# A change to a kernel

A Trainium2 kernel in raw Bass. Each change is traced through the code before it is run; then its result is given, and at the end why.

## The inputs

From the reference program:

~~~python
kernel_name = 'mk_seq_postln_d1_jaxref_r8_0fd8a5'
~~~

The reference program's inputs, by name, type and shape:

~~~text
L0_attn_x: float32 [32, 256, 128]
L0_attn_Ws: float32 [16, 128]
L0_attn_bs: float32 [16]
L0_attn_Wi: float32 [16, 128]
L0_attn_bi: float32 [16]
L0_attn_Wo: float32 [128, 16]
L0_attn_bo: float32 [128]
L0_attn_Wg: float32 [128, 128]
L0_attn_bg: float32 [128]
L0_attn_ln_w: float32 [128]
L0_attn_ln_b: float32 [128]
L0_attn_A: float32 [16, 16]
L0_ffn_gate_w: float32 [8, 128]
L0_ffn_gate_b: float32 [8]
L0_ffn_w1: float32 [8, 128, 176]
L0_ffn_b1: float32 [8, 176]
L0_ffn_w3: float32 [8, 128, 176]
L0_ffn_b3: float32 [8, 176]
L0_ffn_w2: float32 [8, 176, 128]
L0_ffn_b2: float32 [8, 128]
L0_ffn_sw1: float32 [128, 176]
L0_ffn_sb1: float32 [176]
L0_ffn_sw3: float32 [128, 176]
L0_ffn_sb3: float32 [176]
L0_ffn_sw2: float32 [176, 128]
L0_ffn_sb2: float32 [128]
~~~

## The kernel

This version passes the check below. Parts that the changes do not touch are left out, as marked.

~~~python
import concourse.bass as bass
from concourse import mybir
from contextlib import ExitStack
def rnn_gate_moe_block(nc, x, Ws, bs, Wi, bi, Wo, bo, Wg, bg, ln_w, ln_b, A,
                       gate_w, gate_b, w1, b1, w3, b3, w2, b2, sw1, sb1, sw3, sb3, sw2, sb2, out):
    fp32, bf16, int32 = mybir.dt.float32, mybir.dt.bfloat16, mybir.dt.int32
    ALU, ACT, AX = mybir.AluOpType, mybir.ActivationFunctionType, mybir.AxisListType
    B, S, D = x.shape
    N = A.shape[0]
    E, _, H = w1.shape
    P = 128
    STEPS = 16
    TOK = B * STEPS
    Q = TOK // P
    TILES = S // STEPS
# ... lines 16 to 19 left out
    CHUNKS = (16,)
    FIRST = [sum(CHUNKS[:c]) for c in range(len(CHUNKS))]
    LAST = [FIRST[c] + CHUNKS[c] - 1 for c in range(len(CHUNKS))]
    PAGE, HALF = 2 * P, 2
    PAGES = [(2 * TOK * t + E * (PAGE - 1)) // PAGE for t in CHUNKS]
    STRIDE = [TOK * t + PAGE for t in CHUNKS]
    ROW = D + 2
    DEST, GAIN = D, D + 1
    SLOTS_OUT = 2 * TOK * TILES
    W1A, W3A, WB, W2A, W2B, WIDE = 0, P, 2 * P, 3 * P, 4 * P, 5 * P
    BIAS = WB + REST
    REST3 = 64
    ONE, LARGE = 64, 64.0
# ... lines 33 to 39 stand in the diff
                 mid_norm1=25, second=26, x1T=26, x1T_out=27, logits=28, logits_out=28, shared=30),
        15: dict(AT, og=17, ogT=18, x1=18, mid_stats=19, mid_root0=20, mid_root1=20, mid_root2=21, mid_root3=21, mid_norm0=22,
                 mid_norm1=23, second=23, x1T=24, x1T_out=25, logits=26, logits_out=26, shared=28)}
    GROUPS = [(0, 1), (2, 3), (4, 5), (6, 7), (8, 9), (10, 11), (12, 13), (14,), (15,)]
    ROUTE = dict(top=43, tanh=44, exp=47, score=48, best=50, take=52, choose=54, rank=58, place=61, weigh=64, count=64, table=65, scatter=64)
    ROUTE_LATE = {
        13: dict(top=38, tanh=39, exp=40, score=41, best=42, take=43, choose=44, rank=46, place=48, weigh=49, count=49, table=50, scatter=49),
        14: dict(top=34, tanh=34, exp=35, score=36, best=37, take=38, choose=38, rank=39, place=40, weigh=41, count=41, table=42, scatter=41),
        15: dict(top=27, tanh=27, exp=28, score=29, best=30, take=31, choose=31, rank=32, place=32, weigh=33, count=33, table=34, scatter=33)}
# ... lines 49 to 62 stand in the diff
    def event(what, n, after=0):
        found = [k for k in range(TILES) if at(what, k) == n - after]
        return found[0] if found else None
    def group(what, n):
        found = [b for b in range(len(GROUPS)) if routed(what, b) == n]
        return found[0] if found else None
    def group_of(k):
        return next(b for b, tiles in enumerate(GROUPS) if k in tiles)
    def chunk_of(k):
        return max(c for c in range(len(CHUNKS)) if FIRST[c] <= k)
    def closes(b):
        return GROUPS[b][-1] in LAST
    def lay_out_units():
        start = {}
        for k in range(TILES - 1):
# ... lines 78 to 92 stand in the diff
    SHARED_UNIT = {unit[2:4]: u for u, unit in enumerate(UNITS) if unit[1] == "shared"}
    UNIT_OF_PAGE = {unit[2]: u for u, unit in enumerate(UNITS) if unit[1] == "page"}
    BASE_PAGE = [sum(PAGES[:c]) for c in range(len(CHUNKS))]
    HELD = [(at("x1T", k), at("x1T_out", k) + 1) for k in range(TILES)]
# ... lines 97 to 152 left out
                n = max(n, SLOT[UNIT_OF_PAGE[j - NX]]["send"])
            LOAD_AT.append(max(n, LOAD_AT[-1]) if LOAD_AT else n)
    SUM_AT = {}
# ... lines 156 to 162 stand in the diff
    def summed(n, after):
        return SUM_SLOT.get(n - after)
    BEGIN, END = -48, max(SUM_AT.values()) + 14
    def scatters(n):
        found = []
        for b, tiles in enumerate(GROUPS):
# ... lines 169 to 174 left out
    ov = out.rearrange("b (k tq q) d -> k b tq (q d)", tq=STEPS // Q, q=Q)
    with ExitStack() as ctx:
        def sb(name, shape, dt=fp32):
            return ctx.enter_context(nc.sbuf_tensor(name, shape, dt))
        def pb(name, shape=(P, TOK)):
            return ctx.enter_context(nc.psum_tensor(name, list(shape), fp32))
        def sem(name):
            return ctx.enter_context(nc.semaphore(name))
        xs = [nc.dram_tensor(f"xs{c}", (E * STRIDE[c] + PAGE, ROW), fp32).ap() for c in range(len(CHUNKS))]
        ys = nc.dram_tensor("ys", (SLOTS_OUT + PAGE, D), fp32).ap()
        packed = nc.dram_tensor("packed", (E, P, WIDE), fp32).ap()
        ident = sb("ident", [P, P])
# ... lines 187 to 196 left out
        pad = sb("pad", [P, HALF, ROW])
# ... lines 198 to 205 left out
        wsiT, woT, wgT, aT = sb("wsiT", [D, P]), sb("woT", [P, D]), sb("wgT", [D, D]), sb("aT", [P, P])
# ... lines 207 to 212 left out
        xt = [sb(f"xt{i}", [P, Q, D]) for i in range(NT)]
        xn = sb("xn", [P, Q, D])
        xnT = [sb(f"xnT{i}", [D, TOK]) for i in range(2)]
# ... lines 216 to 218 left out
        x1r = [sb(f"x1r{i}", [P, Q, D]) for i in range(2)]
        x1 = sb("x1", [P, NE * 2 * Q, ROW])
        x1T = [[sb(f"x1T{h}_{i}", [D, PAGE]) for i in range(n)] for h, n in enumerate((NS, TILES))]
        yb = [sb(f"yb{k}", [P, Q, D]) for k in range(TILES)]
        NORMS = {"in": 2, "mid": 2, "out": 3}
        stats = {w: [sb(f"stats_{w}{i}", [P, Q, 6]) for i in range(NORMS[w])] for w in NORMS}
        mv = {w: [sb(f"mv_{w}{i}", [P, Q, 2]) for i in range(NORMS[w])] for w in NORMS}
        ve = {w: [sb(f"ve_{w}{i}", [P, Q]) for i in range(NORMS[w])] for w in NORMS}
        rstd = {w: [sb(f"rstd_{w}{i}", [P, Q]) for i in range(NORMS[w])] for w in NORMS}
# ... lines 228 to 246 left out
        page_expert = [sb(f"page_expert{c}", [1, PAGES[c]], int32) for c in range(len(CHUNKS))]
        page_first = [sb(f"page_first{c}", [1, PAGES[c]], int32) for c in range(len(CHUNKS))]
        page_end = [sb(f"page_end{c}", [1, E], int32) for c in range(len(CHUNKS))]
        xp = [sb(f"xp{i}", [P, HALF, ROW]) for i in range(NX)]
        t3a, t3b = [sb(f"t3a{i}", [P, PAGE]) for i in range(2)], [sb(f"t3b{i}", [REST, PAGE]) for i in range(2)]
        z, hid = [sb(f"z{i}", [P, 2 * PAGE]) for i in range(2)], [sb(f"hid{i}", [P, 2 * PAGE]) for i in range(NH)]
# ... lines 253 to 263 stand in the diff
        biases_ready, packed_stored = sem("biases_ready"), sem("packed_stored")
        id_made, const_made, pool_step, consts_ready = sem("id_made"), sem("const_made"), sem("pool_step"), sem("consts_ready")
        setup_dve, setup_tr = sem("setup_dve"), sem("setup_tr")
        state_weights_ready, out_weights_ready = sem("state_weights_ready"), sem("out_weights_ready")
        x_loaded = [sem(f"x_loaded{i}") for i in range(NT)]
        bn_done = {w: sem(f"bn_done_{w}") for w in ("in", "mid", "out")}
        ve_ready = {w: sem(f"ve_ready_{w}") for w in ("in", "mid", "out")}
        mv_ready = {w: sem(f"mv_ready_{w}") for w in ("in", "mid", "out")}
        pool_r, root_step = {w: sem(f"pool_r_{w}") for w in ("in", "out")}, sem("root_step")
        shift_ready = {w: sem(f"shift_ready_{w}") for w in ("in", "mid", "out")}
        normed = {w: sem(f"normed_{w}") for w in ("in", "mid", "out")}
        xnT_ps, xnT_ready, gate_ps, gate_ready = sem("xnT_ps"), sem("xnT_ready"), sem("gate_ps"), sem("gate_ready")
        h_ps, h_ready, ho_ps, og_ready, ogT_ps = sem("h_ps"), sem("h_ready"), sem("ho_ps"), sem("og_ready"), sem("ogT_ps")
        v_ready, second_copied = sem("v_ready"), [sem(f"second_copied{i}") for i in range(NE)]
        half_kept = [sem(f"half_kept{i}") for i in range(NE)]
        x1T_ps, x1T_ready = sem("x1T_ps"), sem("x1T_ready")
        lg_ps, lg_ready, route_step, th_ready = sem("lg_ps"), sem("lg_ready"), sem("route_step"), sem("th_ready")
        held_ready, rank_ps, place_ready, gain_ready = sem("held_ready"), sem("rank_ps"), sem("place_ready"), sem("gain_ready")
        count_ps, table_step, table_ready = sem("count_ps"), sem("table_step"), sem("table_ready")
        dest_made, pad_made, pad_stored = sem("dest_made"), sem("pad_made"), sem("pad_stored")
        xs_scattered = [sem(f"xs_scattered{b}") for b in range(len(GROUPS))]
        xp_loaded, wp_loaded = [sem(f"xp_loaded{i}") for i in range(NX)], [sem(f"wp_loaded{i}") for i in range(NW)]
        xpT_ps, xpT_ready, w3_ps = sem("xpT_ps"), sem("xpT_ready"), sem("w3_ps")
        t3a_ready, t3b_ready = sem("t3a_ready"), sem("t3b_ready")
        za_ready, zb_ready, hid_ready, down_ps = sem("za_ready"), sem("zb_ready"), sem("hid_ready"), sem("down_ps")
# ... lines 289 to 294 stand in the diff
        def wait(eng, s, v):
            if v > 0:
                eng.wait_ge(s, v)
        def step_cols(t):
            tq, q = divmod(t, Q)
            return slice(q * P + tq, (q + 1) * P, STEPS // Q)
# ... lines 301 to 306 stand in the diff
            return x1T[h][k if h else k % NS][:, :]
# ... lines 308 to 314 stand in the diff
        @block.sync
        def _(sp):
            def one_row(v):
                return v.rearrange("(a d) -> a d", a=1)
            def load_x(k):
                if k >= NT:
                    sp.wait_ge(v_ready, k - NT + 1)
                sp.dma_start(xt[k % NT][:, :, :].rearrange("p q d -> p (q d)"), xv[k]).then_inc(x_loaded[k % NT], 16)
            load_x(0)
            for dst, src in ((ws_t, Ws), (wi_t, Wi), (a_t, A), (wg_t, Wg)):
                sp.dma_start(dst[:, :], src).then_inc(state_weights_loaded, 16)
            load_x(1)
            sp.wait_ge(rows_zeroed, 1)
            for dst, src in ((wo_t[:, :], Wo), (gw_t[:, :], gate_w), (woT[N:N + 1, :], one_row(bo))):
                sp.dma_start(dst, src).then_inc(out_weights_loaded, 16)
            load_x(2)
            for r, at, width, src, ssrc in ((0, 0, P, b1[:, 0:P], sb1[0:P]), (1, 0, P, b3[:, 0:P], sb3[0:P]),
                                            (2, 0, REST, b1[:, P:H], sb1[P:H]), (3, REST3, REST, b3[:, P:H], sb3[P:H])):
                sp.dma_start(brow[r * (E + 1):r * (E + 1) + E, at:at + width], src).then_inc(biases_loaded, 16)
                sp.dma_start(brow[r * (E + 1) + E:(r + 1) * (E + 1), at:at + width], one_row(ssrc)).then_inc(biases_loaded, 16)
            sp.dma_start(gb[:, :], gate_b.partition_broadcast(P)).then_inc(gate_b_loaded, 16)
            sp.wait_ge(weights_zeroed, 1)
            for at, width, wsrc, ssrc in ((W1A, P, w1[:, :, 0:P], sw1[:, 0:P]), (W3A, P, w3[:, :, 0:P], sw3[:, 0:P]),
                                          (WB, REST, w1[:, :, P:H], sw1[:, P:H]), (WB + REST3, REST, w3[:, :, P:H], sw3[:, P:H])):
                sp.dma_start(weights[:, E, at:at + width], ssrc).then_inc(weights_loaded, 16)
                sp.dma_start(weights[:, 0:E, at:at + width], wsrc.rearrange("e d h -> d e h")).then_inc(weights_loaded, 16)
            for at, lo, hi in ((W2A, 0, P), (W2B, P, H)):
                sp.dma_start(weights[0:hi - lo, E, at:at + D], sw2[lo:hi, :]).then_inc(weights_loaded, 16)
                sp.dma_start(weights[0:hi - lo, 0:E, at:at + D], w2[:, lo:hi, :].rearrange("e h d -> h e d")).then_inc(weights_loaded, 16)
            sp.dma_start(weights[ONE:ONE + 1, 0:E, W2B:W2B + D], b2.rearrange("(a e) d -> a e d", a=1)).then_inc(weights_loaded, 16)
# ... lines 345 to 351 stand in the diff
            def load_page(j, c):
                i = j - BASE_PAGE[c]
                if i == 0:
                    sp.wait_ge(pad_stored, 16 * (len(CHUNKS) + E * (c + 1)))
                    for b in range(group_of(FIRST[c]), group_of(LAST[c]) + 1):
                        sp.wait_ge(xs_scattered[b], scattered(b))
                if j == 0:
                    sp.wait_ge(packed_stored, 16)
                first = sp.value_load(page_first[c][0:1, i:i + 1], min_val=0, max_val=E * STRIDE[c])
                if j >= NX:
                    sp.wait_ge(y_scattered[j % NY], page_done(j - NX))
                sp.dma_start(xp[j % NX][:, :, :].rearrange("p h f -> p (h f)"),
                             xs[c][bass.ds(first, PAGE), :].rearrange("(p h) f -> p (h f)", h=HALF)).then_inc(xp_loaded[j % NX], 16)
                expert = sp.value_load(page_expert[c][0:1, i:i + 1], min_val=0, max_val=E - 1)
                if j >= NW:
                    sp.wait_ge(down_ps, UNIT_OF_PAGE[j - NW] + 1)
                sp.dma_start(wp[j % NW][:, :], packed[bass.ds(expert, 1)].rearrange("a p f -> (a p) f")).then_inc(wp_loaded[j % NW], 16)
            loads = [(LOAD_AT[j], j, c) for c in range(len(CHUNKS)) for j in range(BASE_PAGE[c], BASE_PAGE[c] + PAGES[c])]
            firsts = {k: c for c, k in enumerate(FIRST)}
            for n in range(BEGIN, END):
# ... lines 372 to 374 left out
                if n == 14:
                    sp.wait_ge(biases_ready, 1)
                    sp.wait_ge(weights_loaded, 16 * 14)
                    sp.dma_start(packed.rearrange("e p f -> p e f"), weights[:, 0:E, :]).then_inc(packed_stored, 16)
                    sp.wait_ge(pad_made, 3)
                    for c in range(len(CHUNKS)):
                        sp.dma_start(xs[c][E * STRIDE[c]:E * STRIDE[c] + PAGE, :].rearrange("(p h) f -> p (h f)", h=HALF),
                                     pad[:, :, :].rearrange("p h f -> p (h f)")).then_inc(pad_stored, 16)
# ... lines 383 to 387 left out
                k = summed(n, -2)
                if k is not None:
                    c = chunk_of(k)
                    if k in firsts:
                        for i in range(NY):
# ... lines 393 to 400 stand in the diff
                    sp.dma_start(x1_rows(k, 1), x1_rows(k, 0)).then_inc(second_copied[k % NE], 16)
                    if k >= APART:
                        sp.dma_start(yb[k][:, HALF:Q, :], x1_rows(k, 0)[:, HALF:Q, :]).then_inc(half_kept[k % NE], 16)
            for i in range(3):
                sp.wait_ge(out_stored[i], 16 * len(range(i, TILES, 3)))
        @block.gpsimd
        def _(g):
            g.memset(ident[:, :], 0.0).then_inc(pool_step, 1)
# ... lines 409 to 413 left out
            def constants():
                g.memset(bz[:, :, E:2 * E], FILLER)
                g.memset(best[:, :, 2:8], FILLER)
                g.memset(pad[:, :, 0:D], 0.0).then_inc(pad_made, 1)
                g.memset(pad[:, :, GAIN:ROW], 0.0).then_inc(pad_made, 1)
                g.iota(pad[:, :, DEST].bitcast(int32), pattern=[[1, HALF]], base=SLOTS_OUT, channel_multiplier=HALF).then_inc(pad_made, 1)
# ... lines 420 to 429 left out
                                base=-1, pattern=[[1, P]], channel_multiplier=-1).then_inc(consts_set, 1)
            def rsqrt(w, turn):
                i = turn % NORMS[w]
# ... lines 433 to 443 stand in the diff
                k = GROUPS[b][t]
                if i == 0:
                    g.wait_ge(gain_ready, b + 1)
# ... lines 447 to 453 left out
            def scatter_out(j):
                g.wait_ge(evacuated, UNIT_OF_PAGE[j] + 1)
# ... lines 456 to 460 left out
            for n in range(BEGIN, END):
# ... lines 462 to 467 left out
                if k is not None:
# ... lines 469 to 472 left out
                    g.iota(dest, pattern=[[1, 2], [2, Q]], base=2 * TOK * k, channel_multiplier=2 * Q).then_inc(dest_made, 1)
                for b, i in scatters(n):
                    scatter_in(b, i)
                for u, j in pages_at("send", n):
                    scatter_out(j)
# ... lines 478 to 486 stand in the diff
            for r, src in enumerate((bg, ln_w, ln_b, bs, bi)):
                act.dma_start(vrow[r:r + 1, 0:src.shape[0]], src.rearrange("(a d) -> a d", a=1)).then_inc(vectors_loaded, 16)
            act.wait_ge(const_made, 1)
            nc.scalar.activation(primer[:, :], neghalf[:, :], ACT.Silu)
            def normalize(w, turn, src, dst, groups):
# ... lines 492 to 501 stand in the diff
                return wp[UNITS[u][2] % NW][base:base + height, BIAS + col:BIAS + col + 1]
            def third_a(u):
                wait(act, za_ready, u - 1)
                act.wait_ge(w3_ps, u + 1)
                nc.scalar.activation(t3a[u % 2][:, :], p3[:, 0:PAGE], ACT.Identity, bias=bias_of(u, 1, P)).then_inc(t3a_ready, 1)
            def third_b(u):
                wait(act, zb_ready, u - 1)
# ... lines 509 to 511 left out
            def silu(u):
                wait(act, down_ps, u - NH + 1)
# ... lines 514 to 516 left out
            for n in range(BEGIN, END):
                if n == AT["xnT_out"]:
                    act.wait_ge(state_weights_ready, 1)
                if 0 <= n < STEPS * TILES:
                    k, t = divmod(n, STEPS)
                    c = step_cols(t)
                    act.wait_ge(h_ps, n + 1)
                    nc.scalar.activation(hT[k % 2][0:N, c], pu[k % 2][0:N, c], ACT.Tanh, bias=bu[:, 0:1]).then_inc(h_ready, 1)
                for q in range(Q):
# ... lines 526 to 532 stand in the diff
                    if k is not None:
                        act.wait_ge(xnT_ps, k + 1)
                        ins = nc.scalar.activation(xnT[k % 2][:, cols], pm[:, cols], ACT.Identity, scale=lnw, bias=lnb)
                        if h:
                            ins.then_inc(xnT_ready, 1)
                    k = event("gate_out", n, h)
                    if k is not None:
                        act.wait_ge(gate_ps, k + 1)
                        wait(act, og_ready, k - NG + 1)
                        ins = nc.scalar.activation(gth[k % NG][:, cols], pm[:, cols], ACT.Tanh, scale=0.5, bias=bgh[:, 0:1])
                        if h:
                            ins.then_inc(gate_ready, 1)
                    k = event("x1T_out", n, h)
                    if k is not None:
                        act.wait_ge(x1T_ps, k + 1)
                        if k >= NS and h == 0:
                            act.wait_ge(lg_ps, k - NS + 1)
                            act.wait_ge(wb_ps, SHARED_UNIT[k - NS, 0] + 1)
# ... lines 551 to 556 stand in the diff
                    j = Q * len(GROUPS[b])
                    nc.scalar.activation(ex8["th"][:, 0:j, :], ex8["ls"][:, 0:j, :], ACT.Tanh, scale=0.125).then_inc(th_ready, 1)
                for u, j in pages_at("xT", n):
# ... lines 560 to 562 left out
                    nc.scalar.activation(xpT[j % NP][:, :], pt[:, 0:PAGE], ACT.Identity).then_inc(xpT_ready, 1)
# ... lines 564 to 570 left out
                for h in range(2):
                    k = summed(n, 7 + h)
                    if k is not None:
# ... lines 574 to 585 stand in the diff
            def link(ins):
                count_of[0] += 1
                ins.then_inc(setup_dve, 1)
                v.wait_ge(setup_dve, count_of[0])
            tt = nc.vector.tensor_tensor
# ... lines 591 to 593 left out
            nc.vector.memset(ones[:, :], 1.0)
            nc.vector.memset(wsiT[:, :], 0.0)
            nc.vector.memset(aT[:, :], 0.0)
# ... lines 597 to 605 stand in the diff
                tt(out=bu[:, :], in0=bsc, in1=bic, op=ALU.add)
                nc.vector.tensor_scalar(out=bgh[:, :], in0=bgc, scalar1=0.5, scalar2=None, op0=ALU.mult)
                nc.vector.tensor_copy(wsiT[:, 0:N], t[:, 0:N])
                nc.vector.tensor_copy(wgT[:, :], t[:, 144:144 + D])
                nc.vector.tensor_copy(aT[0:N, 0:N], t[0:N, 272:272 + N]).then_inc(state_weights_ready, 1)
# ... lines 611 to 627 left out
            def expert_biases():
                v.wait_ge(weights_loaded, 16 * 14)
                v.wait_ge(setup_tr, 3)
                nc.vector.tensor_scalar(out=weights[ONE:ONE + 1, :, W2B:W2B + D], in0=weights[ONE:ONE + 1, :, W2B:W2B + D],
                                        scalar1=1.0 / LARGE, scalar2=None, op0=ALU.mult)
                nc.vector.tensor_copy(weights[:, :, BIAS:BIAS + 4],
                                      ph[:, 0:4 * (E + 1)].rearrange("p (r e) -> p e r", r=4)).then_inc(biases_ready, 1)
            def moments(w, src, turn, parts=(0, 1)):
# ... lines 636 to 642 stand in the diff
                v.wait_ge(bn_done[w], turn + 1)
                for q in range(Q):
                    ins = nc.vector.bn_aggr(out=mv[w][i][:, q, :], in_=stats[w][i][:, q, :])
                ins.then_inc(mv_ready[w], 1)
                v.wait_ge(mv_ready[w], turn + 1)
                if w == "mid":
                    nc.vector.tensor_scalar(out=ve[w][i][:, :], in0=mv[w][i][:, :, 1], scalar1=4 * EPS, scalar2=None,
                                            op0=ALU.add).then_inc(ve_ready[w], 1)
                else:
                    wait(v, pool_r[w], turn - NORMS[w] + 1)
                    nc.vector.tensor_scalar(out=ve[w][i][:, :], in0=mv[w][i][:, :, 1], scalar1=EPS, scalar2=None,
                                            op0=ALU.add).then_inc(ve_ready[w], 1)
            def scale(w, turn):
                i = turn % NORMS[w]
                v.wait_ge(pool_r[w], turn + 1)
                wait(v, normed[w], turn - NORMS[w] + 1)
                nc.vector.scalar_tensor_tensor(out=shift[w][i][:, :], in0=mv[w][i][:, :, 0], scalar=-1.0,
                                               in1=rstd[w][i][:, :], op0=ALU.mult, op1=ALU.mult).then_inc(shift_ready[w], 1)
            def mid_root(k, part):
                y, ve_ = rstd["mid"][k % 2][:, :], ve["mid"][k % 2][:, :]
                if part == 0:
                    v.wait_ge(ve_ready["mid"], k + 1)
                    wait(v, normed["mid"], k - 1)
                    nc.vector.tensor_scalar(out=y.bitcast(int32), in0=ve_.bitcast(int32), scalar1=-0.5, scalar2=GUESS,
                                            op0=ALU.mult, op1=ALU.add).then_inc(root_step, 1)
                else:
                    done = ROOT * k + 3 * part - 2
                    v.wait_ge(root_step, done)
                    nc.vector.scalar_tensor_tensor(out=root_a[:, :], in0=y, scalar=-0.5, in1=y, op0=ALU.mult, op1=ALU.mult).then_inc(root_step, 1)
                    v.wait_ge(root_step, done + 1)
                    tt(out=root_b[:, :], in0=root_a[:, :], in1=ve_, op=ALU.mult).then_inc(root_step, 1)
                    v.wait_ge(root_step, done + 2)
                    nc.vector.scalar_tensor_tensor(out=y, in0=root_b[:, :], scalar=1.5, in1=y, op0=ALU.add, op1=ALU.mult).then_inc(root_step, 1)
# ... lines 676 to 774 left out
            def table(c):
# ... lines 776 to 805 left out
                tt(out=first_f[:, 0:n], in0=first_f[:, 0:n], in1=at_f[:, 0:n], op=ALU.add).then_inc(table_step, 1)
                then(10)
                nc.vector.tensor_scalar(out=page_first[c][:, :], in0=first_f[:, 0:n], scalar1=float(E * STRIDE[c]), scalar2=None,
                                        op0=ALU.min).then_inc(table_ready, 1)
            def packed_of(u):
                return weights[:, E, :] if UNITS[u][1] == "shared" else wp[UNITS[u][2] % NW][:, :]
            def gate_a(u):
                wait(v, hid_ready, u - 1)
                v.wait_ge(t3a_ready, u + 1)
                v.wait_ge(w1_ps, u + 1)
                nc.vector.scalar_tensor_tensor(out=z[u % 2][:, 0:PAGE], in0=p1[:, 0:PAGE], scalar=packed_of(u)[:, BIAS:BIAS + 1],
                                               in1=t3a[u % 2][:, :], op0=ALU.add, op1=ALU.mult).then_inc(za_ready, 1)
            def gate_b(u):
                v.wait_ge(t3b_ready, u + 1)
                nc.vector.scalar_tensor_tensor(out=z[u % 2][0:REST, PAGE:2 * PAGE], in0=ph[0:REST, 0:PAGE],
                                               scalar=packed_of(u)[0:REST, BIAS + 2:BIAS + 3],
                                               in1=t3b[u % 2][:, :], op0=ALU.add, op1=ALU.mult).then_inc(zb_ready, 1)
            def result(u):
                v.wait_ge(down_ps, u + 1)
                y = py[:, 0:PAGE].rearrange("p (h d) -> p h d", h=HALF)
                if UNITS[u][1] == "shared":
                    k, half = UNITS[u][2:4]
                    v.wait_ge(normed["mid"], k + 1)
# ... lines 829 to 834 left out
                    tt(out=yb[k][:, qs, :], in0=y, in1=own, op=ALU.add).then_inc(evacuated, 1)
                else:
                    j = UNITS[u][2]
                    if j >= NY:
                        v.wait_ge(y_scattered[j % NY], page_done(j - NY))
# ... lines 840 to 852 stand in the diff
                if n == -1:
                    other_weights()
                if n == 10:
                    expert_biases()
                k = event("og", n)
                if k is not None:
                    v.wait_ge(ho_ps, k + 1)
                    v.wait_ge(gate_ready, k + 1)
                    nc.vector.scalar_tensor_tensor(out=og[:, :], in0=gth[k % NG][:, :], scalar=1.0, in1=pu[k % 2][:, :],
                                                   op0=ALU.add, op1=ALU.mult).then_inc(og_ready, 1)
                k = event("x1", n)
                if k is not None:
                    v.wait_ge(ogT_ps, k + 1)
                    wait(v, normed["mid"], k - 1)
                    nc.vector.scalar_tensor_tensor(out=x1r[k % 2][:, :, :], in0=xt[k % NT][:, :, :], scalar=4.0,
                                                   in1=pu[k % 2][:, :].rearrange("p (q d) -> p q d", q=Q),
                                                   op0=ALU.mult, op1=ALU.add).then_inc(v_ready, 1)
# ... lines 870 to 876 stand in the diff
                        mid_root(k, part)
                for h in range(2):
                    k = event(f"mid_norm{h}", n)
                    if k is not None:
# ... lines 881 to 890 left out
                        if h:
                            ins.then_inc(normed["mid"], 1)
                k = event("logits_out", n)
                if k is not None:
# ... lines 895 to 897 left out
                    nc.vector.tensor_copy(lg[b % 2][:, t * Q:(t + 1) * Q, :],
                                          pm[:, 0:Q * E].rearrange("p (q e) -> p q e", q=Q)).then_inc(lg_ready, 1)
# ... lines 900 to 905 left out
                if b is not None and closes(b):
# ... lines 907 to 909 left out
                for u in units_at(n, "za", "zb"):
                    if SLOT[u]["za"] == n:
                        gate_a(u)
# ... lines 913 to 933 stand in the diff
        @block.tensor
        def _(pe):
            pe.wait_ge(id_made, 1)
            pe.wait_ge(setup_dve, 3)
            t = p1
            nc.tensor.transpose(t[:, 0:N], wsi_t[:, :], ident[0:N, 0:N])
            nc.tensor.transpose(t[:, 144:144 + D], wg_t[:, :], ident[:, :])
            nc.tensor.transpose(t[0:N, 272:272 + N], a_t[:, :], ident[0:N, 0:N])
            pe.wait_ge(vectors_loaded, 16 * 5)
            nc.tensor.transpose(t[:, 320:352], vrow[:, :], ident[0:32, 0:32]).then_inc(setup_tr, 1)
            def other_weights():
                pe.wait_ge(out_weights_loaded, 16 * 3)
                nc.tensor.transpose(p3[0:N, 16:16 + D], wo_t[:, :], ident[:, :])
                nc.tensor.transpose(p3[:, 288:288 + E], gw_t[:, :], ident[0:E, 0:E]).then_inc(setup_tr, 1)
                pe.wait_ge(biases_loaded, 16 * 8)
                nc.tensor.transpose(ph[:, 0:4 * (E + 1)], brow[:, :], ident[0:4 * (E + 1), 0:4 * (E + 1)]).then_inc(setup_tr, 1)
# ... lines 950 to 976 left out
            def up_w3(u):
                kind, a = UNITS[u][1:3]
                w, src = unit_of(u)
# ... lines 980 to 983 left out
                else:
                    pe.wait_ge(wp_loaded[a % NW], 16 * (a // NW + 1))
                    pe.wait_ge(xpT_ready, a + 1)
                wait(pe, t3a_ready, u)
                nc.tensor.matmul(p3[:, 0:PAGE], w[:, W3A:W3A + P], src, start=True, stop=True).then_inc(w3_ps, 1)
            def up_w1(u):
                w, src = unit_of(u)
                wait(pe, za_ready, u)
                nc.tensor.matmul(p1[:, 0:PAGE], w[:, W1A:W1A + P], src, start=True, stop=True).then_inc(w1_ps, 1)
            def up_rest(u):
                w, src = unit_of(u)
                wait(pe, zb_ready, u)
                nc.tensor.matmul(ph[:, 0:PAGE], w[:, WB:WB + P], src, start=True, stop=True).then_inc(wb_ps, 1)
            def down(u, h):
                w = unit_of(u)[0]
                wait(pe, evacuated, u)
# ... lines 1000 to 1005 left out
            def first_after(what, then, k):
                return sum(at(what, i) < at(then, k) for i in range(TILES))
            def transposer_free(n):
                wait(pe, x1T_ready, sum(at("x1T", k) < n for k in range(TILES)))
                wait(pe, place_ready, sum(routed("rank", b) < n for b in range(len(GROUPS))))
                counts = sum(routed("count", b) < n for b in range(len(GROUPS)) if closes(b))
                wait(pe, table_step, TABLE * (counts - 1) + 1)
                wait(pe, xpT_ready, sum(slot["T"] < n for slot, unit in zip(SLOT, UNITS) if unit[1] == "page"))
# ... lines 1014 to 1024 stand in the diff
                    before = hT[k % 2 if t else 1 - k % 2][:, step_cols((t - 1) % STEPS)]
                    wait(pe, h_ready, n)
                    nc.tensor.matmul(pu[k % 2][:, step_cols(t)], aT[:, :], before, start=False, stop=True,
# ... lines 1028 to 1030 left out
                        down(u, 0)
                    if SLOT[u]["down_too"] == n:
                        down(u, 1)
                k = event("xnT", n)
# ... lines 1035 to 1052 stand in the diff
                if k is not None:
                    nc.tensor.matmul(pu[k % 2][:, PAGE:TOK], wsiT[:, :], xnT[k % 2][:, PAGE:TOK], start=False, stop=True, skip_group_check=True)
                k = event("ho", n)
                if k is not None:
                    pe.wait_ge(h_ready, STEPS * (k + 1))
# ... lines 1058 to 1061 left out
                if k is not None:
                    nc.tensor.matmul(pu[k % 2][:, PAGE:TOK], woT[:, :], hT[k % 2][:, PAGE:TOK], start=True, stop=True).then_inc(ho_ps, 1)
# ... lines 1064 to 1068 left out
                if k is not None:
                    pe.wait_ge(normed["mid"], k + 1)
# ... lines 1071 to 1073 left out
                if k is not None:
                    pe.wait_ge(x1T_ready, k + 1)
                    pe.wait_ge(gate_ready, first_after("gate", "logits", k))
                    wait(pe, lg_ready, k)
# ... lines 1078 to 1086 left out
                if b is not None and closes(b):
                    transposer_free(n)
                    nc.tensor.matmul(pt[:, J * E:J * E + E], ones[:, :], held[b % 2][:, :], start=True, stop=True,
                                     skip_group_check=True).then_inc(count_ps, 1)
                for u, j in pages_at("T", n):
                    pe.wait_ge(xp_loaded[j % NX], 16 * (j // NX + 1))
                    transposer_free(n)
                    wait(pe, xpT_ready, j)
# ... lines 1095 to 1100 stand in the diff
                    if SLOT[u]["w1a"] == n:
                        up_w1(u)
                    if SLOT[u]["wb"] == n:
                        up_rest(u)
# ... lines 1105 to 1122 left out
~~~

## The check

Each version is built for the chip and then run in the instruction-level simulator with its race detector on. The run must end, and the outputs must be finite and agree with the reference within bounds. A version can fail by a data race, a semaphore race, a deadlock, NaN or inf, wrong values, a read of memory that it has not written, or a refusal by the build. The simulator fills memory that was never written with NaN and refuses most reads of bytes that still belong to an earlier tile.

## Change 1, to the kernel above

~~~diff
--- before.py
+++ after.py
@@ -33,7 +33,9 @@
     AT = dict(load=-56, in_stats=-44, in_rstd=-42, in_scale=-34, in_norm=-23, xnT=-19, xnT_out=-17, gate=-14, gate_out=-12, u=-5,
               ho=16, og=19, ogT=21, x1=23, mid_stats=24, mid_root0=25, mid_root1=26, mid_root2=27, mid_root3=28,
               mid_norm0=29, mid_norm1=30, second=31, x1T=31, x1T_out=34, logits=40, logits_out=42, shared=37)
-    AT_LATE = {
+    AT_OWN = {
+        0: dict(AT, xnT=-19, xnT_out=-17, u=-10, gate=0, gate_out=2),
+        1: dict(AT, in_norm=-16, xnT=-12, xnT_out=-10, u=-7, gate=-5, gate_out=-3),
         13: dict(AT, og=18, ogT=19, x1=20, mid_stats=21, mid_root0=22, mid_root1=23, mid_root2=24, mid_root3=25, mid_norm0=26,
                  mid_norm1=27, second=28, x1T=28, x1T_out=29, logits=31, logits_out=32, shared=34),
         14: dict(AT, og=18, ogT=19, x1=20, mid_stats=21, mid_root0=22, mid_root1=22, mid_root2=23, mid_root3=23, mid_norm0=24,
@@ -49,14 +51,14 @@
     PAD_AT, PAGE_AT = 35, 45
     LOOK = 4
     NX, NW, NH, NY, NT, NE, NL, NG, NS, NP, NB = 10, 7, 3, 5, 5, 8, 5, 3, 3, 3, 4
-    APART = 0
+    APART, AFTER = 0, 4
     STAGES = ("T", "xT", "w3a", "w1a", "wb", "t3a", "za", "t3b", "zb", "silu", "down", "down_too", "out", "send")
     SPARSE = dict(zip(STAGES, (0, 0, 1, 2, 4, 2, 4, 8, 9, 12, 21, 25, 29, 30)))
     CLOSING = dict(zip(STAGES, (0, 0, 1, 2, 3, 3, 4, 5, 6, 8, 10, 11, 13, 14)))
     BEHIND = dict(zip(STAGES, (0, 0, 1, 1, 1, 1, 1, 2, 2, 2, 4, 4, 4, 5)))
     DENSE = dict(zip(STAGES, (0, 0, 1, 1, 1, 1, 1, 1, 1, 1, 3, 3, 3, 4)))
     def at(what, k):
-        return STEPS * k + AT_LATE.get(k, AT)[what]
+        return STEPS * k + AT_OWN.get(k, AT)[what]
     def routed(what, b):
         k = GROUPS[b][-1]
         return STEPS * k + ROUTE_LATE.get(k, ROUTE)[what]
@@ -78,15 +80,17 @@
             for g in range(2 if k < APART else 1):
                 start[at("shared", k) + 8 * g] = ("shared", k, g)
         pages_from = STEPS * LAST[-1] + PAGE_AT
-        held_back = [("shared", k, 1) for k in range(APART, TILES)] + [("shared", TILES - 1, 0)]
+        held_back = [("shared", TILES - 1, 0)] + [("shared", k, 1) for k in range(APART, TILES)]
         n = STEPS * TILES
-        for unit in held_back:
+        for unit in held_back[:len(held_back) - AFTER]:
             while n in start:
                 n += 1
             start[n] = unit
             n += 2 if n < routed("weigh", len(GROUPS) - 1) else 1
         for j in range(PAGES[0]):
             start[pages_from + j] = ("page", j, 0)
+        for i, unit in enumerate(held_back[len(held_back) - AFTER:]):
+            start[pages_from + PAGES[0] + i] = unit
         return [(n, *start[n]) for n in sorted(start)]
     UNITS = lay_out_units()
     UNIT_AT = {unit[0]: u for u, unit in enumerate(UNITS)}
@@ -156,7 +160,7 @@
     for c in range(len(CHUNKS)):
         done = SLOT[UNIT_OF_PAGE[BASE_PAGE[c] + PAGES[c] - 1]]["send"] + 4
         for i in range(CHUNKS[c]):
-            SUM_AT[FIRST[c] + i] = done + (4 * i if c + 1 < len(CHUNKS) else 3 * i)
+            SUM_AT[FIRST[c] + i] = done + 3 * i
     SUM_SLOT = {n: k for k, n in SUM_AT.items()}
     SUM_ORDER = sorted(SUM_AT, key=SUM_AT.get)
     TURN = {k: i for i, k in enumerate(SUM_ORDER)}
@@ -253,11 +257,13 @@
         yp = [sb(f"yp{i}", [P, HALF, D]) for i in range(NY)]
         yl = [weights[:, 0:E, :].rearrange("p e f -> p (e f)")[:, i * 2 * TOK:(i + 1) * 2 * TOK].rearrange(
             "p (q c d) -> p q c d", q=Q, c=2) for i in range(NL)]
-        ysum = [sb("ysum", [P, Q, D]), x1r[1]]
+        FOLD = 3
+        ysum = [sb(f"ysum{i}", [P, Q - FOLD, D]) for i in range(2)]
         yo, yn = xt[0:4], [xt[4], xn, x1r[0]]
         pu = [pb(f"pu{i}") for i in range(2)]
         pm = pb("pm")
         pt, p1, p3, ph, py = pb("pt"), pb("p1"), pb("p3"), pb("ph"), pb("py")
+        po = [pu[0], pu[1], pm, pt]
         vectors_loaded, biases_loaded, rows_zeroed = sem("vectors_loaded"), sem("biases_loaded"), sem("rows_zeroed")
         state_weights_loaded, out_weights_loaded = sem("state_weights_loaded"), sem("out_weights_loaded")
         weights_zeroed, weights_loaded, gate_b_loaded = sem("weights_zeroed"), sem("weights_loaded"), sem("gate_b_loaded")
@@ -289,6 +295,7 @@
         w1_ps, wb_ps = sem("w1_ps"), sem("wb_ps")
         evacuated, y_scattered = sem("evacuated"), [sem(f"y_scattered{i}") for i in range(NY)]
         yl_loaded, ysum_ready, yo_ready = [sem(f"yl_loaded{i}") for i in range(NL)], sem("ysum_ready"), sem("yo_ready")
+        po_ps = sem("po_ps")
         out_stored = [sem(f"out_stored{i}") for i in range(3)]
         consts_set = sem("consts_set")
         block = ctx.enter_context(nc.Block())
@@ -301,6 +308,8 @@
         def x1_rows(k, c):
             first = (k % NE) * 2 * Q + c * Q
             return x1[:, first:first + Q, 0:D]
+        def summed_rows(i, q):
+            return po[i % 4][:, q * D:(q + 1) * D] if q < FOLD else yo[i % 4][:, q, :]
         def kept_of(k):
             return len(range(k, APART - 1, -NE))
         def x1T_half(k, h):
@@ -308,7 +317,7 @@
         def scattered(b):
             return 16 * 2 * Q * len(GROUPS[b])
         TABLE, ROOT = 10, 10
-        IDLE = {-19: 24, -14: 8, -5: 8}
+        IDLE = {-19: 12, -10: 4}
         GUESS = float(0x5f3759df)
         def page_done(j):
             return 32 * (j // NY + 1)
@@ -345,7 +354,7 @@
             sp.dma_start(weights[ONE:ONE + 1, E, W2B:W2B + D], one_row(sb2)).then_inc(weights_loaded, 16)
             def pads(c):
                 sp.wait_ge(table_ready, c + 1)
-                for e in range(E):
+                for e in range(0, E, 2):
                     end = sp.value_load(page_end[c][0:1, e:e + 1], min_val=e * STRIDE[c], max_val=e * STRIDE[c] + TOK * CHUNKS[c])
                     sp.dma_start(xs[c][bass.ds(end, PAGE), :].rearrange("(p h) f -> p (h f)", h=HALF),
                                  pad[:, :, :].rearrange("p h f -> p (h f)")).then_inc(pad_stored, 16)
@@ -393,8 +402,14 @@
                             last = max(j for j in range(BASE_PAGE[c] + PAGES[c]) if j % NY == i)
                             sp.wait_ge(y_scattered[i], page_done(last))
                     wait(sp, ysum_ready, TURN[k] - NL + 1)
+                    wait(sp, po_ps, TURN[k] - NL + 1)
                     sp.dma_start(yl[TURN[k] % NL][:, :, :, :].rearrange("p q c d -> p (q c d)"),
                                  ys[2 * TOK * k:2 * TOK * (k + 1), :].rearrange("(p r) d -> p (r d)", p=P)).then_inc(yl_loaded[TURN[k] % NL], 16)
+                k = summed(n, 9)
+                if k is not None:
+                    i = TURN[k]
+                    sp.wait_ge(normed["out"], i + 1)
+                    sp.dma_start(ov[k], yn[i % 3][:, :, :].rearrange("p q d -> p (q d)")).then_inc(out_stored[i % 3], 16)
                 k = event("second", n)
                 if k is not None:
                     sp.wait_ge(normed["mid"], k + 1)
@@ -433,11 +448,6 @@
                 g.wait_ge(ve_ready[w], turn + 1)
                 wait(g, normed[w], turn - NORMS[w] + 1)
                 g.tensor_tensor(out=rstd[w][i][:, :], in0=ve[w][i][:, :], in1=neghalf[:, :], op=ALU.pow).then_inc(pool_r[w], 1)
-            def add_loaded(i):
-                g.wait_ge(yl_loaded[i % NL], 16 * (i // NL + 1))
-                wait(g, yo_ready, i - 1)
-                g.tensor_tensor(out=ysum[i % 2][:, :, :], in0=yl[i % NL][:, :, 0, :], in1=yl[i % NL][:, :, 1, :],
-                                op=ALU.add).then_inc(ysum_ready, 1)
             def scatter_in(b, i):
                 t, rest = divmod(i, 2 * Q)
                 c, q = divmod(rest, Q)
@@ -478,9 +488,6 @@
                 k = summed(n, 4)
                 if k is not None:
                     rsqrt("out", TURN[k])
-                k = summed(n, 0)
-                if k is not None and k >= FIRST[-1]:
-                    add_loaded(TURN[k])
         @block.scalar
         def _(act):
             act.wait_ge(rows_zeroed, 1)
@@ -492,10 +499,16 @@
                 i = turn % NORMS[w]
                 act.wait_ge(shift_ready[w], turn + 1)
                 for q in groups:
-                    ins = nc.scalar.activation(dst[:, q, :], src[:, q, :], ACT.Identity, scale=rstd[w][i][:, q:q + 1],
+                    ins = nc.scalar.activation(dst[:, q, :], src(q), ACT.Identity, scale=rstd[w][i][:, q:q + 1],
                                                bias=shift[w][i][:, q:q + 1])
                 if groups[-1] == Q - 1:
                     ins.then_inc(normed[w], 1)
+            def pads(c):
+                act.wait_ge(table_ready, c + 1)
+                for e in range(1, E, 2):
+                    end = act.value_load(page_end[c][0:1, e:e + 1], min_val=e * STRIDE[c], max_val=e * STRIDE[c] + TOK * CHUNKS[c])
+                    act.dma_start(xs[c][bass.ds(end, PAGE), :].rearrange("(p h) f -> p (h f)", h=HALF),
+                                  pad[:, :, :].rearrange("p h f -> p (h f)")).then_inc(pad_stored, 16)
             def bias_of(u, col, height, base=0):
                 if UNITS[u][1] == "shared":
                     return weights[base:base + height, E, BIAS + col:BIAS + col + 1]
@@ -526,7 +539,7 @@
                     k = event("in_norm", n, q)
                     if k is not None:
                         wait(act, xnT_ps, k)
-                        normalize("in", k, xt[k % NT], xn, (q,))
+                        normalize("in", k, lambda q: xt[k % NT][:, q, :], xn, (q,))
                 for h in range(2):
                     cols = slice(h * PAGE, (h + 1) * PAGE)
                     k = event("xnT_out", n, h)
@@ -551,6 +564,9 @@
                         ins = nc.scalar.activation(x1T_half(k, h), pt[:, cols], ACT.Identity)
                         if h:
                             ins.then_inc(x1T_ready, 1)
+                for c in range(len(CHUNKS)):
+                    if n == STEPS * LAST[c] + PAD_AT:
+                        pads(c)
                 b = group("tanh", n)
                 if b is not None:
                     act.wait_ge(route_step, 22 * b + 2)
@@ -574,12 +590,8 @@
                         i = TURN[k]
                         if h == 0:
                             wait(act, out_stored[i % 3], 16 * (i // 3))
-                        normalize("out", i, yo[i % 4], yn[i % 3], (2 * h, 2 * h + 1))
-                k = summed(n, 9)
-                if k is not None:
-                    i = TURN[k]
-                    act.wait_ge(normed["out"], i + 1)
-                    act.dma_start(ov[k], yn[i % 3][:, :, :].rearrange("p q d -> p (q d)")).then_inc(out_stored[i % 3], 16)
+                        for q in (2 * h, 2 * h + 1):
+                            normalize("out", i, lambda q: summed_rows(i, q), yn[i % 3], (q,))
         @block.vector
         def _(v):
             count_of = [0]
@@ -597,9 +609,10 @@
             nc.vector.memset(hT[0][:, :], 1.0)
             link(nc.vector.memset(hT[1][:, :], 1.0))
             link(nc.vector.memset(hT[1][0:N, step_cols(STEPS - 1)], 0.0))
-            def state_weights():
+            def sum_weights():
                 v.wait_ge(state_weights_loaded, 16 * 4)
                 link(tt(out=wsi_t[:, :], in0=ws_t[:, :], in1=wi_t[:, :], op=ALU.add))
+            def state_weights():
                 v.wait_ge(setup_tr, 1)
                 t = p1
                 link(nc.vector.tensor_copy(vcol[:, :], t[:, 320:352]))
@@ -636,7 +649,7 @@
                 i = turn % NORMS[w]
                 for h in parts:
                     for q in (2 * h, 2 * h + 1):
-                        ins = nc.vector.bn_stats(out=stats[w][i][:, q, :], in_=src[:, q, :])
+                        ins = nc.vector.bn_stats(out=stats[w][i][:, q, :], in_=src(q))
                 if 1 not in parts:
                     return
                 ins.then_inc(bn_done[w], 1)
@@ -840,13 +853,15 @@
                     tt(out=yp[j % NY][:, :, :], in0=y, in1=xp[j % NX][:, :, GAIN].unsqueeze(2).to_broadcast([P, HALF, D]),
                        op=ALU.mult).then_inc(evacuated, 1)
             for n in range(BEGIN, END):
-                if n == -34:
+                if n == -35:
+                    sum_weights()
+                if n == -33:
                     state_weights()
                 for h in range(2):
                     k = event("in_stats", n, h)
                     if k is not None:
                         v.wait_ge(x_loaded[k % NT], 16 * (k // NT + 1))
-                        moments("in", xt[k % NT], k, (h,))
+                        moments("in", lambda q: xt[k % NT][:, q, :], k, (h,))
                 k = event("in_scale", n)
                 if k is not None:
                     scale("in", k)
@@ -870,7 +885,7 @@
                 k = event("mid_stats", n)
                 if k is not None:
                     v.wait_ge(v_ready, k + 1)
-                    moments("mid", x1r[k % 2], k)
+                    moments("mid", lambda q: x1r[k % 2][:, q, :], k)
                 for part in range(4):
                     k = event(f"mid_root{part}", n)
                     if k is not None:
@@ -913,21 +928,24 @@
                     if SLOT[u]["zb"] == n:
                         gate_b(u)
                 k = summed(n, 0)
-                if k is not None and k < FIRST[-1]:
+                if k is not None:
                     i = TURN[k]
                     v.wait_ge(yl_loaded[i % NL], 16 * (i // NL + 1))
                     wait(v, yo_ready, i - 1)
-                    tt(out=ysum[i % 2][:, :, :], in0=yl[i % NL][:, :, 0, :], in1=yl[i % NL][:, :, 1, :], op=ALU.add).then_inc(ysum_ready, 1)
+                    tt(out=ysum[i % 2][:, :, :], in0=yl[i % NL][:, FOLD:Q, 0, :], in1=yl[i % NL][:, FOLD:Q, 1, :],
+                       op=ALU.add).then_inc(ysum_ready, 1)
                 k = summed(n, 2)
                 if k is not None:
                     i = TURN[k]
                     v.wait_ge(ysum_ready, i + 1)
                     wait(v, normed["out"], i - 3)
-                    tt(out=yo[i % 4][:, :, :], in0=ysum[i % 2][:, :, :], in1=yb[k][:, :, :], op=ALU.add).then_inc(yo_ready, 1)
+                    tt(out=yo[i % 4][:, FOLD:Q, :], in0=ysum[i % 2][:, :, :], in1=yb[k][:, FOLD:Q, :], op=ALU.add).then_inc(yo_ready, 1)
                 k = summed(n, 3)
                 if k is not None:
-                    v.wait_ge(yo_ready, TURN[k] + 1)
-                    moments("out", yo[TURN[k] % 4], TURN[k])
+                    i = TURN[k]
+                    v.wait_ge(yo_ready, i + 1)
+                    v.wait_ge(po_ps, i + 1)
+                    moments("out", lambda q: summed_rows(i, q), i)
                 k = summed(n, 6)
                 if k is not None:
                     scale("out", TURN[k])
@@ -1014,11 +1032,24 @@
             def hold_clock(times):
                 for _ in range(times):
                     nc.tensor.matmul(py[:, 0:PAGE], ones[:, :], ones[:, :].unsqueeze(1).to_broadcast([P, HALF, P]), start=True, stop=True)
+            def last_sum(k):
+                i = TURN[k]
+                if i == 0:
+                    pe.wait_ge(v_ready, TILES)
+                    pe.wait_ge(lg_ready, TILES)
+                    pe.wait_ge(xpT_ready, PAGES[0])
+                pe.wait_ge(yl_loaded[i % NL], 16 * (i // NL + 1))
+                pe.wait_ge(evacuated, max(SHARED_UNIT[k, h] for h in range(HALF)) + 1)
+                wait(pe, normed["out"], i - 3)
+                bank = po[i % 4][:, 0:FOLD * D].rearrange("p (q d) -> p q d", q=FOLD)
+                nc.tensor.matmul(bank, ident[:, :], yl[i % NL][:, 0:FOLD, 0, :], start=True, stop=False)
+                nc.tensor.matmul(bank, ident[:, :], yl[i % NL][:, 0:FOLD, 1, :], start=False, stop=False)
+                nc.tensor.matmul(bank, ident[:, :], yb[k][:, 0:FOLD, :], start=False, stop=True).then_inc(po_ps, 1)
             first_down = SLOT[0]["down"]
             for n in range(BEGIN, END):
                 if n < first_down:
                     hold_clock(IDLE.get(n, 0) if n < 0 else 2 if n < 16 else 1)
-                if n == -2:
+                if n == 1:
                     other_weights()
                 if 0 <= n < STEPS * TILES:
                     k, t = divmod(n, STEPS)
@@ -1035,18 +1066,20 @@
                 if k is not None:
                     pe.wait_ge(normed["in"], k + 1)
                     wait(pe, lg_ready, first_after("logits", "xnT", k))
+                    wait(pe, gate_ready, first_after("gate", "xnT", k))
                     four_transposes(pm, lambda q: xn[:, q, :], xnT_ps)
                 k = event("gate", n)
+                if k is not None:
+                    pe.wait_ge(xnT_ready, k + 1)
+                    nc.tensor.matmul(pm[:, 0:PAGE], wgT[:, :], xnT[k % 2][:, 0:PAGE], start=True, stop=True)
+                k = event("gate", n, 1)
+                if k is not None:
+                    nc.tensor.matmul(pm[:, PAGE:TOK], wgT[:, :], xnT[k % 2][:, PAGE:TOK], start=True, stop=True).then_inc(gate_ps, 1)
+                k = event("u", n)
                 if k is not None:
                     pe.wait_ge(xnT_ready, k + 1)
                     if k == 0:
                         pe.wait_ge(state_weights_ready, 1)
-                    nc.tensor.matmul(pm[:, 0:PAGE], wgT[:, :], xnT[k % 2][:, 0:PAGE], start=True, stop=True)
-                k = event("gate", n, 1)
-                if k is not None:
-                    nc.tensor.matmul(pm[:, PAGE:TOK], wgT[:, :], xnT[k % 2][:, PAGE:TOK], start=True, stop=True).then_inc(gate_ps, 1)
-                k = event("u", n)
-                if k is not None:
                     wait(pe, v_ready, k - 1)
                     nc.tensor.matmul(pu[k % 2][:, 0:PAGE], wsiT[:, :], xnT[k % 2][:, 0:PAGE], start=True, stop=True, skip_group_check=True)
                 k = event("u", n, 1)
@@ -1095,6 +1128,9 @@
                     for h in range(HALF):
                         ins = nc.tensor.transpose(pt[:, h * P:(h + 1) * P], xp[j % NX][:, h, 0:D], ident[:, :])
                     ins.then_inc(xpT_ps, 1)
+                k = summed(n, 1)
+                if k is not None:
+                    last_sum(k)
                 for u in units_at(n, "w3a", "w1a", "wb"):
                     if SLOT[u]["w3a"] == n:
                         up_w3(u)
~~~

### Trace

1. The diff hunk by hunk.
- `AT_LATE` becomes `AT_OWN`, with own timelines for tiles 0 and 1 (xnT, gate, u).
- `AFTER = 4` is added, and `at` reads `AT_OWN`.
- `lay_out_units` puts `("shared", TILES - 1, 0)` first and four units after the pages.
- `SUM_AT` uses step 3.
- `ysum` becomes two buffers [P, 1, D]; `po` names the banks `pu[0]`, `pu[1]`, `pm`, `pt`; semaphore `po_ps` and helper `summed_rows` are new; `IDLE` is changed.
- The pads are split between SP (even e) and Activation (odd e).
- The output store moves from Activation to SP; the yl load also waits `po_ps`.
- GpSimd's `add_loaded` is removed, and Vector takes row 3 of every sum.
- `normalize` and `moments` take functions.
- `sum_weights` is split from `state_weights`.
- TensorE gains `last_sum`, moves `other_weights` to n=1, moves the state-weights wait to `u`, and gains a `gate_ready` wait before the `xnT` transposes.

2. Tile timelines. `at(what, k) = 16*k + ...`, with 16 tiles.
- Tile 0: xnT at -19, xnT_out -17, u -10, gate 0 (second half 1), gate_out 2 (second half 3).
- Tile 1: in_norm at 0, xnT 4, xnT_out 6, u 9, gate 11 (second half 12), gate_out 13 (second half 14).
- Tile 2 uses the plain `AT`: in_norm at 9, xnT 13, xnT_out 15, gate 18, gate_out 20.
- All three share bank `pm`. Tile 2's transposes at 13 meet tile 1's gate evacuation at 13 and 14.

3. The new wait `wait(pe, gate_ready, first_after("gate", "xnT", k))`. `first_after` counts the tiles with `at("gate", i) < at("xnT", k)`.
- k=0: at xnT = -19 the count is 0, so there is no wait.
- k=1: at xnT = 4 only gate 0 lies before, so the count is 1. Activation's increment for tile 0 comes at n=3 (h=1). TensorE blocks at n=4, after its n=4 step, so Activation can reach n=3. This trip is satisfied.
- k=2: at xnT = 13, gates at 0 and 11 lie before and tile 2's gate at 18 does not, so the count is 2.
- A middle tile k=5: xnT at 61; gates at 0, 11, 18, 34, 50 lie before and tile 5's at 66 does not. Tile 4's gate_out is at 52 and 53, well before 61, so it is satisfied.

4. Can `gate_ready` reach 2 while TensorE stands at n=13? Activation increments it under `if h: ins.then_inc(gate_ready, 1)` for `event("gate_out", n, h)`. With h=1 that event needs `at == n - 1`, and `at` is 13, so the increment is issued in Activation's iteration n=14.
 Iteration n=14 begins with `act.wait_ge(h_ps, n + 1)`, a wait for 15. It precedes the `for h in range(2)` loop in program order on that engine.

5. Who raises `h_ps` to 15? The recurrent matmul of step n stands at the top of TensorE's iteration n, `nc.tensor.matmul(pu[k % 2][:, step_cols(t)], aT...)`, before the `xnT` event. The line carrying its increment is left out. The printed consumer requires n+1 at step n, and TensorE itself does `wait(pe, h_ready, n)` at step n, so the pair advances one per step. By n=13 TensorE has issued steps 0..13, which gives 14. The fifteenth belongs to n=14, which TensorE reaches only after n=13's `xnT` block.
 Step 14 also needs `h_ready` at 14, from Activation's n=13, which is available. It is only TensorE's position in its program that holds it.

6. The cycle is therefore closed:
- TensorE at n=13 waits for `gate_ready >= 2`.
- Activation at n=14 waits for `h_ps >= 15`, in front of the instruction that supplies `gate_ready` 2.
- TensorE would supply 15 only at n=14.
 The partial reorder that the Trainium skill's TensorE page states is only for LDWEIGHTS; matmuls stay in program order. No other printed line increments `gate_ready`. Could `h_ps` be raised without step 14? Activation would then read columns not yet computed, so the printed protocol excludes it.

7. Does anything stop the run before n=13?
- `sum_weights` on Vector at -35 waits `state_weights_loaded`, and its result goes through `link`. TensorE's opening waits `setup_dve, 3`; the links before it include the two hT memsets and the sum, as before.
- `state_weights` at -33 waits `setup_tr, 1`, issued in TensorE's opening.
- Activation waits `state_weights_ready` at `AT["xnT_out"]` = -17, which Vector issued at -33.
- `u` for tile 0 at -10 waits `xnT_ready` 1, raised by Activation at -16. That is satisfied.
- `other_weights` on TensorE at n=1, with Vector's `other_weights` at n=-1: Vector may stand waiting for `setup_tr` until TensorE's n=1. TensorE at n=0 and 1 needs gate work from Activation and no Vector result of that span, so nothing closes.
- Gate 0 at n=0 needs `xnT_ready`, already 1.

8. Second place: unit layout. `held_back` now begins with (15, 0), and `n = STEPS * TILES` = 256. The starts already taken near there are 242 and 254, so `start[256]` is tile 15's half 0. Tile 15's x1T transposes are at 240+24 = 264, with evacuation at 265. Every stage table gives w3a an offset of 1, so `up_w3` would stand at about 257 on TensorE, seven slots before its own transposes. A wait for `x1T_ready` 16 there would be a second deadlock. The slot builder and the wait line are left out, so this remains only a possible fault; both readings come later than n=13.

9. Folded sums.
- A bank uses 3*128*4 = 1536 bytes of 2048. The matmuls use start, none, stop, as the PSUM page of the Trainium skill lists the flags over a group.
- Bank reuse: `wait(pe, normed["out"], i - 3)` covers turn i-4, the previous user of bank i%4.
- The first use waits `v_ready`, `lg_ready` and `xpT_ready`, which clears the readers of pu, pm and pt.
- `yl` slot reuse is held by both `ysum_ready` and `po_ps`.
- Vector takes no two PSUM inputs: `yo` row 3 comes from SBUF.

10. Moved DMA work.
- SP's store of turn i comes at SUM+9, and Activation's wait for `out_stored` of turn i-3 falls at SUM+7, two slots before turn i's own store; turn i-3's store is at SUM(i), so it is issued earlier.
- The pads from two queues raise `pad_stored`, and the only wait is for the full total, so partial fills cannot mislead it.

11. Weighing. The cycle at n=13/14 between `gate_ready` and `h_ps` holds on every schedule, and is met early in the scan. The tile 15 unit, if real, comes later and would most likely hang as well. The forecast is that the kernel stops with TensorE waiting on `gate_ready` and Activation on `h_ps`.

Verdict before the run: it deadlocks (chance of passing: 5 in 100).

### Result

The version deadlocked.

~~~text
DeadlockException: Deadlock detected!
simulate(): machine quiescent with 47 timeline(s) still parked — deadlock:
  core 0 I-2456: parked on SemWait { wait: SyncWait { sync_type: semaphore, id: 126, ant_name: Some("ve_ready_in"), wait_mode: sem_ge_imm, wait_value: Some(5), wait_reg: None }, receive_overhead_ns: 8 }
  core 0 I-3561: parked on SemWait { wait: SyncWait { sync_type: semaphore, id: 145, ant_name: Some("h_ps"), wait_mode: sem_ge_imm, wait_value: Some(15), wait_reg: None }, receive_overhead_ns: 8 }
  core 0 I-5987: parked on SemWait { wait: SyncWait { sync_type: semaphore, id: 147, ant_name: Some("ho_ps"), wait_mode: sem_ge_imm, wait_value: Some(1), wait_reg: None }, receive_overhead_ns: 11 }
[cut]
~~~

## Trying a fix

Step 6 found it: the message's `h_ps` 15 is Activation's wait at n=14, before tile 1's second `gate_out`, for which TensorE waits at n=13. Vector's `ho_ps` 1 merely follows. Tile 1's gate must end a slot earlier; step 8's likely tile 15 self-wait is mended too.

~~~diff
--- before.py
+++ after.py
@@ -36,5 +36,5 @@
     AT_OWN = {
         0: dict(AT, xnT=-19, xnT_out=-17, u=-10, gate=0, gate_out=2),
-        1: dict(AT, in_norm=-16, xnT=-12, xnT_out=-10, u=-7, gate=-5, gate_out=-3),
+        1: dict(AT, in_norm=-16, xnT=-12, xnT_out=-10, u=-7, gate=-6, gate_out=-4),
         13: dict(AT, og=18, ogT=19, x1=20, mid_stats=21, mid_root0=22, mid_root1=23, mid_root2=24, mid_root3=25, mid_norm0=26,
                  mid_norm1=27, second=28, x1T=28, x1T_out=29, logits=31, logits_out=32, shared=34),
@@ -81,5 +81,6 @@
                 start[at("shared", k) + 8 * g] = ("shared", k, g)
         pages_from = STEPS * LAST[-1] + PAGE_AT
-        held_back = [("shared", TILES - 1, 0)] + [("shared", k, 1) for k in range(APART, TILES)]
+        held_back = [("shared", k, 1) for k in range(APART, TILES - AFTER)] + [("shared", TILES - 1, 0)]
+        held_back += [("shared", k, 1) for k in range(TILES - AFTER, TILES)]
         n = STEPS * TILES
         for unit in held_back[:len(held_back) - AFTER]:
~~~

Tile 1's gate stands at 10 and 11 and its evacuation at 12 and 13. Activation's n=13 needs only `h_ps` 14, which TensorE issues before its `xnT` wait, so the cycle opens. Tile 15's half 0 moves from 256 to 277, after its evacuation at 265 and 266, with the same set of starts and four units still after the pages. The left-out slot builder and a hidden fault in the folded sums remain the risk; passing is more likely than not. Chance of passing: 77 in 100.

The patched version passed the check.

The pass confirms that ending tile 1's gate earlier opens the cycle; the patched version was not run on a chip. That hunk cures the fault. The `held_back` hunk guesses at left-out lines, was not tested alone, and gives up tile 15's early unit. "must" is too strong: tile 2's `xnT` could move later instead. "needs only `h_ps` 14" omits `gate_ps` 2, which TensorE issues at n=11.

## Why change 1 failed

The rule comes from the code: each engine meets its waits in program order, so the last increment that a wait counts must not stand behind work that the waiting engine issues later. Before the change, tile 1's gate was evacuated at 16-12=4 and 5, long before 13, and the `xnT` transposes had no wait on `gate_ready`. The same streams would hang a chip (not run); the Trainium skill's page on debugging hangs lists unsatisfiable semaphore waits as a cause.

The trace in hindsight. The forecast of a deadlock was right, and steps 2 to 6 decided it.

Step 5 rested on a left-out line for the `h_ps` increment, and the message agrees with it. Step 8 left a second deadlock open. The patched version moves that unit, so its pass does not decide the doubt, and the slot builder that would is left out. Step 7 leaned on partly unseen setup lines, and the pass raises no objection there. Its "gate work from Activation" is misnamed: at n=0 and 1 TensorE waits for `xnT_ready` 1 and `h_ready` 1, and the conclusion stands.

To carry over. When a tile's timeline is shifted or a wait is added in a slot-scheduled kernel, place the last increment that the wait counts in its engine's own slot. Then check that no wait ahead of it there needs, directly or through another engine, work that the waiting engine issues later.
